# A change to a kernel

A Trainium2 kernel in Tile for eight cores. Each change is traced through the code before it is run; then its result is given, and at the end why.

## The inputs

From the reference program:

~~~python
kernel_name = 'mk_flamingo_gated_d1_seqx_r4_610644'
~~~

The reference program's inputs, by name, type and shape, before any split over the cores:

~~~text
x: bfloat16 [1, 2048, 256]
ctx_1024: bfloat16 [1, 1601, 256]
g_xattn: bfloat16 [1]
g_ffn: bfloat16 [1]
L0_xattn_Wq: bfloat16 [256, 32]
L0_xattn_bq: bfloat16 [32]
L0_xattn_Wk: bfloat16 [256, 32]
L0_xattn_bk: bfloat16 [32]
L0_xattn_Wv: bfloat16 [256, 32]
L0_xattn_bv: bfloat16 [32]
L0_xattn_Wo: bfloat16 [32, 256]
L0_xattn_bo: bfloat16 [256]
L0_ffn_router_w: bfloat16 [256, 8]
L0_ffn_router_b: bfloat16 [8]
L0_ffn_w1: bfloat16 [8, 256, 1024]
L0_ffn_b1: bfloat16 [8, 1024]
L0_ffn_w2: bfloat16 [8, 1024, 256]
L0_ffn_b2: bfloat16 [8, 256]
~~~

## The kernel

This version passes the check below.

~~~python
import concourse.bass as bass
import concourse.tile as tile
from concourse import mybir
from concourse.masks import make_identity
from concourse.kernels.custom_comms.mesh import tile_mesh_allgather_device, tile_mesh_alltoall_device
F32 = mybir.dt.float32
BF16 = mybir.dt.bfloat16
ACTF = mybir.ActivationFunctionType
ALU = mybir.AluOpType
AX = mybir.AxisListType
ENG = mybir.EngineType
S = 2048
SK = 1601
D = 256
NT = 13
E = 8
DFF = 1024
TOPK = 512
SCALE = 1.0 / (32.0 ** 0.5)
GROUPS = [list(range(8))]
NPASS = 6
LOCAL = 577
KW = [128, 128, 128, 128, 65, 128]
KWJ = [128, 128, 128, 128, 65] + [128] * 8
def input_shard_spec():
    return {"x": (None, ("core_a", "core_b", "hbm"), None)}
def kernel(tc, ins, outs):
    nc = tc.nc
    out = outs[0]
    ins = {k: v[:] for k, v in ins.items()}
    x = ins["x"][0]
    ctx = ins["ctx_1024"][0]
    with tc.sbuf_pool(name="const", bufs=1) as cp, \
            tc.sbuf_pool(name="work", bufs=2) as wp, \
            tc.manual_schedule(engines={ENG.PE, ENG.Activation, ENG.DVE, ENG.SP, ENG.Pool}):
        body(tc, nc, ins, out, x, ctx, cp, wp)
def body(tc, nc, ins, out, x, ctx, cp, wp):
    with tc.psum_pool(name="ps_h", bufs=2) as ps_h, \
            tc.psum_pool(name="ps_o", bufs=1) as ps_o, \
            tc.psum_pool(name="ps_m", bufs=1) as ps_m:
        x_sb = cp.tile([128, 2, D], BF16, name="x_sb")
        c_sb = cp.tile([128, 6, D], BF16, name="c_sb")
        wqkv = cp.tile([128, 3, 2, 32], BF16, name="wqkv")
        brow = cp.tile([1, 2, 32], BF16, name="brow")
        bvb = cp.tile([128, 32], BF16, name="bvb")
        wo = cp.tile([33, D], BF16, name="wo")
        gl = cp.tile([128, 2], BF16, name="gl")
        wr_b = cp.tile([128, 2, E], BF16, name="wr_b")
        rb_b = cp.tile([128, E], BF16, name="rb_b")
        b1n = cp.tile([64, 128], BF16, name="b1n")
        b2 = cp.tile([E, D], BF16, name="b2")
        warm = cp.tile([128, 1], F32, name="warm")
        dummy = cp.tile([128, 512], BF16, name="dummy")
        idb = cp.tile([128, 128], BF16, name="idb")
        make_identity(nc, idb[:])
        nc.gpsimd.dma_start(out=brow[:, 0], in_=ins["L0_xattn_bq"].unsqueeze(0))
        nc.gpsimd.dma_start(out=brow[:, 1], in_=ins["L0_xattn_bk"].unsqueeze(0))
        nc.vector.memset(warm[:], 0.0)
        nc.vector.memset(dummy[:], 0.0)
        wqa = cp.tile([128, 2, 2, 4, 32], BF16, name="wqa")
        nc.vector.memset(wqa[:], 0.0)
        rows = cp.tile([1, 6, 4, 32], BF16, name="rows")
        nc.vector.memset(rows[:], 0.0)
        for hh in range(4):
            nc.vector.memset(rows[:, hh, :, 1 + 4 * hh:5 + 4 * hh], 1.0)
        nc.vector.memset(rows[:, 5, :, 0:1], 1.0)
        ones = cp.tile([128, 128], BF16, name="ones")
        nc.vector.memset(ones[:], 1.0)
        va = cp.tile([128, 5, 8, 5], BF16, name="va")
        nc.vector.memset(va[:], 1.0)
        kvo = cp.tile([128, 168], BF16, name="kvo")
        nc.vector.memset(kvo[:, 128:168], 1.0)
        kvg = cp.tile([128, 8, 168], BF16, name="kvg")
        nc.scalar.dma_start(out=wqkv[:, 0], in_=ins["L0_xattn_Wq"].rearrange("(k p) c -> p k c", p=128))
        nc.scalar.dma_start(out=wqkv[:, 1], in_=ins["L0_xattn_Wk"].rearrange("(k p) c -> p k c", p=128))
        nc.scalar.activation(warm[:], warm[:], ACTF.Exp)
        nc.sync.dma_start(out=x_sb[:, 0], in_=x[0:128])
        nc.sync.dma_start(out=c_sb[:, 0:4], in_=ctx[0:512].rearrange("(t p) d -> p t d", p=128))
        nc.scalar.dma_start(out=wqkv[:, 2], in_=ins["L0_xattn_Wv"].rearrange("(k p) c -> p k c", p=128))
        nc.scalar.dma_start(out=bvb[:], in_=ins["L0_xattn_bv"].partition_broadcast(128))
        pid = nc.sync.partition_id()
        nc.sync.dma_start(out=c_sb[:, 5], in_=ctx[bass.ds(pid * 128 + LOCAL, 128)])
        nc.sync.dma_start(out=c_sb[0:65, 4], in_=ctx[512:LOCAL])
        nc.sync.dma_start(out=x_sb[:, 1], in_=x[128:256])
        w1 = [cp.tile([128, 2, DFF], BF16, name=f"w1_{e}") for e in range(E)]
        w2 = [cp.tile([128, 8, D], BF16, name=f"w2_{e}") for e in range(E)]
        def load_w1(e):
            nc.sync.dma_start(out=w1[e][:], in_=ins["L0_ffn_w1"][e].rearrange("(k p) f -> p k f", p=128))
        nc.sync.dma_start(out=b1n[:], in_=ins["L0_ffn_b1"].rearrange("e (f p) -> (e f) p", p=128))
        nc.sync.dma_start(out=wo[0:32], in_=ins["L0_xattn_Wo"])
        nc.sync.dma_start(out=wo[32:33], in_=ins["L0_xattn_bo"].unsqueeze(0))
        nc.sync.dma_start(out=gl[:, 0:1], in_=ins["g_xattn"].partition_broadcast(128))
        load_w1(0)
        nc.sync.dma_start(out=gl[:, 1:2], in_=ins["g_ffn"].partition_broadcast(128))
        nc.sync.dma_start(out=wr_b[:], in_=ins["L0_ffn_router_w"].rearrange("(k p) e -> p k e", p=128))
        nc.sync.dma_start(out=rb_b[:], in_=ins["L0_ffn_router_b"].partition_broadcast(128))
        nc.sync.dma_start(out=b2[:], in_=ins["L0_ffn_b2"])
        for e in range(1, E):
            load_w1(e)
        for e in range(E):
            nc.sync.dma_start(out=w2[e][:], in_=ins["L0_ffn_w2"][e].rearrange("(f p) d -> p f d", p=128))
        mhalf = cp.tile([128, 1], F32, name="mhalf")
        nc.gpsimd.memset(mhalf[:], -0.5)
        idf = cp.tile([128, 128], F32, name="idf")
        dsel = cp.tile([128, 16], BF16, name="dsel")
        dth = cp.tile([128, 16], F32, name="dth")
        thm = cp.tile([128, 1], F32, name="thm")
        dc = cp.tile([128, NPASS], F32, name="dc")
        thr = cp.tile([128, NPASS + 1], F32, name="thr")
        io16 = cp.tile([128, 16], F32, name="io16")
        mean_w = cp.tile([128, 128], F32, name="mean_w")
        ots = [cp.tile([33, 128], BF16, name=f"ot{t}") for t in range(2)]
        def late_constants():
            make_identity(nc, idf[:])
            nc.gpsimd.iota(io16[:], [[1, 16]], base=1, channel_multiplier=0, allow_small_or_imprecise_dtypes=True)
            nc.gpsimd.memset(mean_w[:], 1.0 / D)
            for t in range(2):
                nc.gpsimd.memset(ots[t][32:33], 1.0)
        def search_constants():
            with nc.allow_low_precision("0 and 1"):
                nc.vector.tensor_reduce(dsel[:], idb[:].rearrange("p (r n) -> p n r", n=16), AX.X, ALU.add)
            nc.vector.tensor_tensor(dth[:], dsel[:], io16[:], ALU.mult)
            nc.vector.tensor_reduce(thm[:], dth[:], AX.X, ALU.add)
            for i in range(NPASS):
                d = (17.0 ** -(i + 2) if i + 1 < NPASS else 0.0) - 17.0 ** -(i + 1)
                nc.vector.tensor_scalar(dc[:, i:i + 1], thm[:], d, None, ALU.mult)
            nc.vector.tensor_scalar(thr[:, 0:1], thm[:], 1.0 / 17.0, None, ALU.mult)
        def stats(src):
            st = wp.tile([128, 6], F32, name="st", tag="st")
            mv = wp.tile([128, 2], F32, name="mv", tag="mv")
            nc.vector.bn_stats(st[:], src)
            nc.vector.bn_aggr(mv[:], st[:])
            rs = wp.tile([128, 1], F32, name="rs", tag="rs")
            ve = wp.tile([128, 1], F32, name="ve", tag="ve")
            nc.vector.tensor_scalar(ve[:], mv[:, 1:2], 1e-5, None, ALU.add)
            nc.gpsimd.tensor_tensor(rs[:], ve[:], mhalf[:], ALU.pow)
            return mv, rs
        cols = cp.tile([128, 6], F32, name="cols")
        xnt = cp.tile([128, 2, 2, 128], BF16, name="xnt")
        qbd = [cp.tile([128, 4, 128], BF16, name=f"qbd{t}") for t in range(2)]
        def qnorm(t):
            mv, rs = stats(x_sb[:, t])
            xn = wp.tile([128, D], BF16, name="xn", tag="xn")
            nc.vector.tensor_scalar(xn[:], x_sb[:, t], mv[:, 0:1], rs[:, 0:1], ALU.subtract, ALU.mult)
            return xn
        def qtr(t, xn):
            pxt = ps_m.tile([128, 2, 128], BF16, name="pxt", tag="m")
            for k in range(2):
                nc.tensor.transpose(pxt[:, k], xn[:, k * 128:(k + 1) * 128], idb[:])
            nc.vector.tensor_copy(xnt[:, t], pxt[:])
        def qproj(t):
            pq = ps_m.tile([128, 128], F32, name="pq", tag="m")
            for k in range(2):
                nc.tensor.matmul(pq[:], lhsT=wqa[:, 0, k].rearrange("p g r -> p (g r)"), rhs=xnt[:, t, k], start=k == 0, stop=k == 1)
            nc.vector.scalar_tensor_tensor(
                qbd[t][:], pq[:].unsqueeze(1).to_broadcast([128, 4, 128]), cols[:, 4:5],
                cols[:, 0:4].unsqueeze(2).to_broadcast([128, 4, 128]), ALU.add, ALU.mult)
        ct = [cp.tile([128, 6, 128], BF16, name=f"ct{k}") for k in range(2)]
        kt = cp.tile([128, LOCAL], BF16, name="kt")
        ctf = [c[:].rearrange("p t q -> p (t q)") for c in ct]
        def kv_tr(pool, tag, js, act=False):
            n = len(js)
            w = sum(KW[j] for j in js)
            ptr = pool.tile([128, 2, n * 128], BF16, name="ptr", tag=tag)
            for i, j in enumerate(js):
                for k in range(2):
                    nc.tensor.transpose(ptr[:, k, i * 128:i * 128 + KW[j]], c_sb[0:KW[j], j, k * 128:(k + 1) * 128], idb[0:KW[j], 0:KW[j]])
            o = js[0] * 128
            if act:
                nc.vector.tensor_copy(ctf[0][:, o:o + w], ptr[:, 0, 0:w])
                nc.scalar.copy(ctf[1][:, o:o + w], ptr[:, 1, 0:w])
            else:
                for k in range(2):
                    nc.vector.tensor_copy(ctf[k][:, o:o + w], ptr[:, k, 0:w])
        def kv_k(pool, tag, js, dst, act=False):
            w = sum(KW[j] for j in js)
            o = js[0] * 128
            pk = pool.tile([128, w], F32, name="pk", tag=tag)
            for k in range(2):
                nc.tensor.matmul(pk[:], lhsT=wqa[:, 1, k].rearrange("p g r -> p (g r)"), rhs=ctf[k][:, o:o + w], start=k == 0, stop=k == 1)
            if act:
                nc.scalar.activation(dst, pk[:], ACTF.Identity, bias=cols[:, 5:6])
            else:
                nc.vector.tensor_scalar(dst, pk[:], cols[:, 5:6], None, ALU.add)
        def kv_v(pool, tag, js, dst):
            n = len(js)
            w = KW[js[0]]
            pv = pool.tile([128, n, 32], F32, name="pv", tag=tag)
            for i, j in enumerate(js):
                for k in range(2):
                    nc.tensor.matmul(pv[0:w, i], lhsT=ct[k][:, j, 0:w], rhs=wqkv[:, 2, k], start=k == 0, stop=k == 1)
            nc.vector.tensor_tensor(
                dst, pv[0:w, 0:n].rearrange("p t (h d) -> p t h d", h=8),
                bvb[0:w].rearrange("p (h d) -> p h d", h=8).unsqueeze(1).to_broadcast([w, n, 8, 4]), ALU.add)
        def ktile(j):
            return kt[:, j * 128:j * 128 + KWJ[j]] if j < 5 else kvg[:, j - 5, 0:128]
        def vtile(j, h):
            return va[0:KWJ[j], j, h] if j < 5 else kvg[:, j - 5, 128 + 5 * h:133 + 5 * h]
        x1 = cp.tile([128, 2, D], F32, name="x1")
        p_all = cp.tile([128, 2, E], F32, name="p_all")
        xtb = cp.tile([128, 2, 2, 128], BF16, name="xtb")
        tg = cp.tile([128, 2], F32, name="tg")
        wr = cp.tile([128, 2, E], F32, name="wr")
        rb = cp.tile([128, E], F32, name="rb")
        b1c = cp.tile([128, 64], F32, name="b1c")
        def scores(ps_s, t, j):
            w = KWJ[j]
            s = ps_s.tile([128, 2, 512], F32, name="s", tag="s")
            for half in range(2):
                g = 32 * (2 * (j % 2) + half)
                nc.tensor.matmul(s[0:w, half], lhsT=ktile(j)[g:g + 17],
                                 rhs=qbd[t][g:g + 17].rearrange("p h q -> p (h q)"), start=True, stop=True)
            ex = wp.tile([128, 8, 128], BF16, name="ex", tag="ex", bufs=3)
            nc.scalar.activation(ex[0:w].rearrange("p h q -> p (h q)"), s[0:w].rearrange("p a b -> p (a b)"), ACTF.Exp, scale=SCALE)
            return ex
        def av(o, ex, j):
            w = KWJ[j]
            for h in range(8):
                nc.tensor.matmul(o[:, h], lhsT=ex[0:w, h], rhs=vtile(j, h), start=(j == 0 and h == 0),
                                 stop=(j == NT - 1 and h == 7), skip_group_check=True)
        def post(t, o):
            r = wp.tile([128, 8], F32, name="r", tag="r")
            nc.vector.reciprocal(r[:], o[:, :, 4])
            on = wp.tile([128, 8, 4], BF16, name="on", tag="on")
            nc.vector.tensor_tensor(on[:], o[:, :, 0:4], r[:].unsqueeze(2).to_broadcast([128, 8, 4]), ALU.mult)
            yield
            pt = ps_m.tile([32, 128], BF16, name="pt", tag="m")
            nc.tensor.transpose(pt[:], on[:].rearrange("p h d -> p (h d)"), idb[:])
            nc.vector.tensor_copy(ots[t][0:32], pt[:])
            yield
            pp = ps_m.tile([128, D], F32, name="pp", tag="m")
            nc.tensor.matmul(pp[:], lhsT=ots[t][:], rhs=wo[:], start=True, stop=True)
            nc.vector.scalar_tensor_tensor(x1[:, t], pp[:], tg[:, 0:1], x_sb[:, t], ALU.mult, ALU.add)
            mv, rs = stats(x1[:, t])
            yield
            px = ps_m.tile([128, 2, 128], F32, name="px", tag="m")
            for k in range(2):
                nc.tensor.transpose(px[:, k], x1[:, t, k * 128:(k + 1) * 128], idf[:])
            xtf = wp.tile([128, 2, 128], F32, name="xtf", tag="xtf")
            nc.vector.tensor_copy(xtf[:], px[:])
            xb = wp.tile([128, D], BF16, name="xb", tag="xb")
            nc.vector.tensor_scalar(xb[:], x1[:, t], mv[:, 0:1], rs[:, 0:1], ALU.subtract, ALU.mult)
            yield
            pl = ps_m.tile([128, E], F32, name="pl", tag="m")
            for k in range(2):
                nc.tensor.matmul(pl[:], lhsT=xtf[:, k], rhs=wr[:, k], start=k == 0, stop=k == 1)
            pxb = ps_o.tile([128, 2, 128], BF16, name="pxb", tag="o") if t == 1 else ps_h.tile([128, 2, 128], BF16, name="pxb", tag="h")
            for k in range(2):
                nc.tensor.transpose(pxb[:, k], xb[:, k * 128:(k + 1) * 128], idb[:])
            lg = wp.tile([128, E], F32, name="lg", tag="lg")
            nc.vector.scalar_tensor_tensor(lg[:], pl[:], rs[:, 0:1], rb[:], ALU.mult, ALU.add)
            nm = wp.tile([128, 1], F32, name="nm", tag="nm")
            nc.vector.tensor_reduce(nm[:], lg[:], AX.X, ALU.max, negate=True)
            ss = wp.tile([128, 1], F32, name="ss", tag="ss")
            nc.scalar.activation(lg[:], lg[:], ACTF.Exp, bias=nm[:], accum_out=ss[:])
            nc.vector.tensor_copy(xtb[:, t], pxb[:])
            rr = wp.tile([128, 1], F32, name="rr", tag="rr")
            nc.vector.reciprocal(rr[:], ss[:])
            nc.vector.tensor_scalar(p_all[:, t], lg[:], rr[:], None, ALU.mult)
        h1 = {}
        todo1 = [(t, g) for t in range(2) for g in range(16)]
        cnt = [0]
        def bank(name):
            cnt[0] += 1
            if ps_y is None or cnt[0] % 2:
                return ps_h.tile([128, 512], F32, name=name, tag="h")
            return ps_y.tile([128, 512], F32, name=name, tag="y")
        ps_y = None
        def mm1(eng, hbank=False):
            if not todo1:
                return
            t, g = todo1.pop(0)
            e, fq = divmod(g, 2)
            if fq == 0:
                h1[t, e] = cp.tile([128, 8, 128], BF16, name=f"h1_{t}_{e}")
            ht = h1[t, e]
            ph = (ps_h.tile([128, 512], F32, name="ph", tag="h") if hbank else bank("ph"))[:].rearrange("p (a b) -> p a b", a=4)
            for i in range(4):
                f = fq * 4 + i
                for k in range(2):
                    nc.tensor.matmul(ph[:, i], lhsT=w1[e][:, k, f * 128:(f + 1) * 128], rhs=xtb[:, t, k], start=k == 0, stop=k == 1)
            b = b1c[:, g * 4:g * 4 + 4]
            if eng == "v":
                hu = wp.tile([128, 4, 128], BF16, name="hu", tag="hu", bufs=2)
                nc.vector.tensor_tensor(hu[:], ph, b[:].unsqueeze(2).to_broadcast([128, 4, 128]), ALU.add)
                nc.vector.tensor_scalar(ht[:, fq * 4:fq * 4 + 4], hu[:], 0.0, None, ALU.max)
            else:
                for i in range(4):
                    nc.scalar.activation(ht[:, fq * 4 + i], ph[:, i], ACTF.Relu, bias=b[:, i:i + 1])
        def wcopy(i):
            for par in range(2):
                nc.vector.tensor_copy(wqa[:, i, :, 2 * par:2 * par + 2, 1:17],
                                      wqkv[:, i].rearrange("p k (h c) -> p k h c", h=2))
        mv, rs = stats(x_sb[:, 0])
        wcopy(0)
        wcopy(1)
        xn0 = wp.tile([128, D], BF16, name="xn", tag="xn")
        nc.vector.tensor_scalar(xn0[:], x_sb[:, 0], mv[:, 0:1], rs[:, 0:1], ALU.subtract, ALU.mult)
        for i in range(2):
            for par in range(2):
                nc.vector.tensor_copy(rows[:, 4 + i, 2 * par:2 * par + 2, 1:17], brow[:, i].rearrange("o (h c) -> o h c", h=2))
        with tc.psum_pool(name="ps_s", bufs=2) as ps_s:
            pd = ps_s.tile([128, 512], F32, name="pd", tag="s")
            for i in range(7):
                nc.tensor.matmul(pd[:], lhsT=dummy[:, 0:128], rhs=dummy[:], start=True, stop=True)
            loc = list(range(4))
            kv_tr(ps_h, "h", loc, act=True)
            qtr(0, xn0)
            pcol = ps_o.tile([128, 6], F32, name="pcol", tag="o")
            for c in range(6):
                nc.tensor.matmul(pcol[:, c:c + 1], lhsT=rows[:, c].rearrange("o g r -> o (g r)"), rhs=ones[0:1, 0:1], start=True, stop=True)
            nc.vector.tensor_copy(cols[:], pcol[:])
            qproj(0)
            kv_tr(ps_h, "h", [5])
            kv_k(ps_s, "s", loc, kt[:, 0:512], act=True)
            kv_k(ps_h, "h", [5], kvo[:, 0:128])
            seq = [(t, j) for t in range(2) for j in range(NT)]
            exs = {0: scores(ps_s, 0, 0), 1: scores(ps_s, 0, 1)}
            kv_v(ps_o, "o", [5], kvo[:, 128:168].rearrange("p (t h d) -> p t h d", t=1, h=8)[:, :, :, 0:4])
            tile_mesh_allgather_device(tc, kvg[:], kvo[:], "R p f -> S p R f", replica_groups=GROUPS)
            late_constants()
            o = {}
            kv_v(ps_m, "m", loc, va[:, 0:4, :, 0:4])
            gen = None
            for n, (t, j) in enumerate(seq):
                if n + 2 < len(seq):
                    exs[n + 2] = scores(ps_s, *seq[n + 2])
                if j == 0:
                    o[t] = ps_o.tile([128, 8, 5], F32, name="o", tag="o")
                av(o[t], exs.pop(n), j)
                if n == 0:
                    kv_tr(ps_h, "h", [4])
                if n == 1:
                    kv_k(ps_h, "h", [4], kt[:, 512:LOCAL])
                    kv_v(ps_m, "m", [4], va[0:65, 4:5, :, 0:4])
                    xn1 = qnorm(1)
                if n == 5:
                    qtr(1, xn1)
                if n == 6:
                    qproj(1)
                if n == 8:
                    nc.vector.tensor_copy(wr[:], wr_b[:])
                    pcs = ps_m.tile([128, E], F32, name="pcs", tag="m")
                    for k in range(2):
                        nc.tensor.matmul(pcs[:], lhsT=mean_w[:], rhs=wr[:, k], start=k == 0, stop=k == 1)
                    nc.vector.tensor_tensor(wr[:], wr[:], pcs[:].unsqueeze(1).to_broadcast([128, 2, E]), ALU.subtract)
                    search_constants()
                    nc.vector.tensor_copy(rb[:], rb_b[:])
                    pb1 = ps_m.tile([128, 64], BF16, name="pb1", tag="m")
                    nc.tensor.transpose(pb1[:], b1n[:], idb[0:64, 0:64])
                    nc.vector.tensor_copy(b1c[:], pb1[:])
                if n == 9:
                    nc.scalar.activation(tg[:], gl[:], ACTF.Tanh)
                if n == 12:
                    gen = post(0, o[0])
                    next(gen)
                if n in (13, 14, 17, 18):
                    next(gen, None)
                if n == 18:
                    for eng in "vavav":
                        mm1(eng)
                if n > 18:
                    mm1("v")
                    if n % 2:
                        mm1("a")
        gt = cp.tile([128, 2, E], F32, name="gt")
        y = cp.tile([128, 2, D], BF16, name="y")
        with tc.psum_pool(name="ps_y", bufs=4, reuse_waits="tile") as ps_y:
            def mm2(t, e):
                py = (ps_y.tile([128, 512], F32, name="py", tag="y") if t == 0 or e >= 4 else ps_h.tile([128, 512], F32, name="py", tag="h"))[:].rearrange("p (a b) -> p a b", a=2)
                (pys if t == 0 else pyb).append(py)
                for i in range(2):
                    for f in range(8):
                        nc.tensor.matmul(py[:, i], lhsT=h1[t, e + i][:, f], rhs=w2[e + i][:, f], start=f == 0, stop=f == 7)
                        if f % 4 == 3:
                            yield
            def mm2h(c):
                for q in range(2):
                    py = (ps_h.tile([128, 512], F32, name="py", tag="h") if c == 0 else ps_y.tile([128, 512], F32, name="py", tag="y"))[:].rearrange("p (a b) -> p a b", a=4)
                    pyb.append(py)
                    for i in range(4):
                        e = 4 * q + i
                        for f in range(8):
                            nc.tensor.matmul(py[:, i], lhsT=h1[1, e][:, f], rhs=w2[e][:, f, c * 128:(c + 1) * 128], start=f == 0, stop=f == 7)
            def gateh(c):
                cs = slice(c * 128, (c + 1) * 128)
                for e in range(E):
                    py = pyb[2 * c + e // 4][:, e % 4]
                    nc.vector.scalar_tensor_tensor(x1[:, 1, cs] if e < 7 else yb[c][:], py, gt[:, 1, e:e + 1], x1[:, 1, cs], ALU.mult, ALU.add)
            yb = [cp.tile([128, 128], BF16, name=f"yb{c}") for c in range(2)]
            def quanta():
                for e in (0, 2):
                    yield from mm2(0, e)
            work2 = quanta()
            def fill(n):
                for _ in range(n):
                    if len(todo1) > 16:
                        mm1("a", hbank=True)
                    else:
                        next(work2, None)
            pyb = []
            def gate(t, e, py):
                for i in range(2):
                    nc.vector.scalar_tensor_tensor(x1[:, t] if e + i < 7 else y[:, t], py[:, i], gt[:, t, e + i:e + i + 1], x1[:, t], ALU.mult, ALU.add)
            pys = []
            for k, _ in enumerate(post(1, o[1])):
                fill((1, 1, 2, 2, 1)[k])
            ev = cp.tile([128, 8, 2], F32, name="ev")
            tile_mesh_alltoall_device(tc, ev[:], p_all[:], "R p t S -> S p R t", replica_groups=GROUPS)
            while len(pys) < 2 or len(todo1) > 16:
                fill(1)
            for _ in work2:
                pass
            evr = cp.tile([128, 2, 8, 16], F32, name="evr")
            nc.vector.tensor_copy(evr[:], ev[:].rearrange("p r t -> p t r").unsqueeze(3).to_broadcast([128, 2, 8, 16]))
            mm1("a")
            mm1("v")
            pvl = ps_m.tile([128, 2, 128], F32, name="pvl", tag="m")
            for t in range(2):
                nc.tensor.matmul(pvl[:, t], lhsT=evr[:, t].rearrange("p r n -> p (r n)"), rhs=idf[:], start=True, stop=True)
            for i in range(NPASS):
                cm = wp.tile([128, 256], BF16, name="cm", tag="cm")
                cn = wp.tile([128, 1], BF16, name="cn", tag="cn")
                with nc.allow_low_precision("counts up to 256 are exact in bf16"):
                    nc.vector.tensor_scalar(cm[:], pvl[:].rearrange("p a b -> p (a b)"), thr[:, i:i + 1], None, ALU.is_ge, ALU.add, accum_out=cn[:])
                u = wp.tile([128, 1], F32, name="u", tag="u")
                nc.vector.tensor_tensor(u[:], thr[:, i:i + 1], dc[:, i:i + 1], ALU.add)
                pc = ps_o.tile([128, 16], F32, name="pc", tag="o")
                if i in (1, 3, 5):
                    mm1("v")
                mm1("a")
                if i in (0, 2, 4):
                    mm1("a")
                nc.tensor.matmul(pc[:], lhsT=cn[:].to_broadcast([128, 128]), rhs=dsel[:], start=True, stop=True)
                ok = wp.tile([128, 16], F32, name="ok", tag="ok")
                nk = wp.tile([128, 1], F32, name="nk", tag="nk")
                nc.vector.tensor_scalar(ok[:], pc[:], float(TOPK) - 0.5, None, ALU.is_ge, ALU.add, accum_out=nk[:])
                nc.vector.scalar_tensor_tensor(thr[:, i + 1:i + 2], nk[:], 17.0 ** -(i + 1), u[:], ALU.mult, ALU.add)
            mine = thr[:, NPASS:NPASS + 1]
            tha = cp.tile([128, 8, 1], F32, name="tha")
            tile_mesh_allgather_device(tc, tha[:], mine, "R p f -> S p R f", replica_groups=GROUPS)
            while todo1:
                mm1("av"[len(todo1) % 2], hbank=True)
            for _ in mm2(0, 4):
                pass
            nc.vector.tensor_tensor(gt[:], p_all[:], tha[:].rearrange("p a b -> p (b a)").unsqueeze(1).to_broadcast([128, 2, E]), ALU.is_ge)
            nc.vector.scalar_tensor_tensor(gt[:], gt[:], tg[:, 1:2], p_all[:], ALU.mult, ALU.mult)
            def bias2a(t):
                pg = ps_m.tile([E, 128], F32, name="pg", tag="m")
                nc.tensor.transpose(pg[:], gt[:, t], idf[:])
                gtt = wp.tile([E, 128], BF16, name="gtt", tag="gtt")
                nc.vector.tensor_copy(gtt[:], pg[:])
                return gtt
            def bias2b(t, gtt):
                pb = ps_m.tile([128, D], F32, name="pb", tag="m")
                nc.tensor.matmul(pb[:], lhsT=gtt[:], rhs=b2[:], start=True, stop=True)
                nc.vector.tensor_tensor(x1[:, t], x1[:, t], pb[:], ALU.add)
            ya = cp.tile([128, 8, D], BF16, name="ya")
            yc = [cp.tile([128, 8, 128], BF16, name=f"yc{c}") for c in range(2)]
            ov = out[0].rearrange("(r t p) d -> t p r d", p=128, t=2)
            gtts = [bias2a(t) for t in range(2)]
            for t in range(2):
                bias2b(t, gtts[t])
            for _ in mm2(0, 6):
                pass
            for i, e in enumerate(range(0, E, 2)):
                gate(0, e, pys[i])
            tile_mesh_allgather_device(tc, ya[:], y[:, 0], "R p d -> S p R d", replica_groups=GROUPS)
            nc.sync.dma_start(out=ov[0], in_=ya[:])
            for c in range(2):
                mm2h(c)
                gateh(c)
                tile_mesh_allgather_device(tc, yc[c][:], yb[c][:], "R p d -> S p R d", replica_groups=GROUPS)
                nc.sync.dma_start(out=ov[1][:, :, c * 128:(c + 1) * 128], in_=yc[c][:])
~~~

## The check

Each version is built for the chip and then run in the instruction-level simulator with its race detector on. The run must end, and the outputs must be finite and agree with the reference within bounds. A version can fail by a data race, a semaphore race, a deadlock, NaN or inf, wrong values, a read of memory that it has not written, or a refusal by the build. The simulator fills memory that was never written with NaN and refuses most reads of bytes that still belong to an earlier tile. Tile gives a tile its slot at its first write; tiles of one tag take their slots in the order in which the code first writes them, while other ready work may be reordered; a deadlock over slots is found when the kernel is built. The race detector takes semaphore waits and drains, with what follows from them, as order. Queue order serves between TensorE's matmuls and transposes, except in the row-tile case below; on another engine it does not order a compute instruction's write after an earlier compute instruction's read, whatever the distance. It also counts as data races, when nothing orders them, two engines on one PSUM bank and 32-partition quadrant, reads included; two matmuls from different row tiles of one tiling mode into one bank and quadrant; and two Pool instructions in which different Q7 cores both read or both write the same 16 partitions, the cores being counted from each operand's start partition. A wait on an engine's compute instruction covers its earlier compute instructions. Most reads of SBUF or PSUM bytes last written under another tensor's name are refused, padding included.

## Change 1, to the kernel above

~~~diff
--- before.py
+++ after.py
@@ -90,11 +90,11 @@
         nc.sync.dma_start(out=wo[0:32], in_=ins["L0_xattn_Wo"])
         nc.sync.dma_start(out=wo[32:33], in_=ins["L0_xattn_bo"].unsqueeze(0))
         nc.sync.dma_start(out=gl[:, 0:1], in_=ins["g_xattn"].partition_broadcast(128))
-        load_w1(0)
         nc.sync.dma_start(out=gl[:, 1:2], in_=ins["g_ffn"].partition_broadcast(128))
         nc.sync.dma_start(out=wr_b[:], in_=ins["L0_ffn_router_w"].rearrange("(k p) e -> p k e", p=128))
         nc.sync.dma_start(out=rb_b[:], in_=ins["L0_ffn_router_b"].partition_broadcast(128))
         nc.sync.dma_start(out=b2[:], in_=ins["L0_ffn_b2"])
+        load_w1(0)
         for e in range(1, E):
             load_w1(e)
         for e in range(E):
@@ -262,7 +262,9 @@
         cnt = [0]
         def bank(name):
             cnt[0] += 1
-            if ps_y is None or cnt[0] % 2:
+            if ps_y is None:
+                return (ps_m if cnt[0] % 3 == 0 else ps_h).tile([128, 512], F32, name=name, tag="m" if cnt[0] % 3 == 0 else "h")
+            if cnt[0] % 2:
                 return ps_h.tile([128, 512], F32, name=name, tag="h")
             return ps_y.tile([128, 512], F32, name=name, tag="y")
         ps_y = None
@@ -338,54 +340,55 @@
                     qtr(1, xn1)
                 if n == 6:
                     qproj(1)
-                if n == 8:
+                if n == 7:
                     nc.vector.tensor_copy(wr[:], wr_b[:])
+                    nc.vector.tensor_copy(rb[:], rb_b[:])
+                    search_constants()
+                if n == 9:
                     pcs = ps_m.tile([128, E], F32, name="pcs", tag="m")
                     for k in range(2):
                         nc.tensor.matmul(pcs[:], lhsT=mean_w[:], rhs=wr[:, k], start=k == 0, stop=k == 1)
                     nc.vector.tensor_tensor(wr[:], wr[:], pcs[:].unsqueeze(1).to_broadcast([128, 2, E]), ALU.subtract)
-                    search_constants()
-                    nc.vector.tensor_copy(rb[:], rb_b[:])
                     pb1 = ps_m.tile([128, 64], BF16, name="pb1", tag="m")
                     nc.tensor.transpose(pb1[:], b1n[:], idb[0:64, 0:64])
                     nc.vector.tensor_copy(b1c[:], pb1[:])
-                if n == 9:
+                if n == 10:
                     nc.scalar.activation(tg[:], gl[:], ACTF.Tanh)
                 if n == 12:
                     gen = post(0, o[0])
                     next(gen)
-                if n in (13, 14, 17, 18):
+                if n in (13, 14, 15, 16):
                     next(gen, None)
-                if n == 18:
+                if n == 16:
                     for eng in "vavav":
                         mm1(eng)
-                if n > 18:
+                if n > 16 and len(todo1) > 17:
                     mm1("v")
-                    if n % 2:
+                    if n % 3 == 1:
                         mm1("a")
         gt = cp.tile([128, 2, E], F32, name="gt")
         y = cp.tile([128, 2, D], BF16, name="y")
         with tc.psum_pool(name="ps_y", bufs=4, reuse_waits="tile") as ps_y:
             def mm2(t, e):
                 py = (ps_y.tile([128, 512], F32, name="py", tag="y") if t == 0 or e >= 4 else ps_h.tile([128, 512], F32, name="py", tag="h"))[:].rearrange("p (a b) -> p a b", a=2)
-                (pys if t == 0 else pyb).append(py)
+                pys.append(py)
                 for i in range(2):
                     for f in range(8):
                         nc.tensor.matmul(py[:, i], lhsT=h1[t, e + i][:, f], rhs=w2[e + i][:, f], start=f == 0, stop=f == 7)
                         if f % 4 == 3:
                             yield
             def mm2h(c):
-                for q in range(2):
+                for e0, ne in ((0, 4), (4, 4)) if c == 0 else ((0, 4), (4, 2), (6, 2)):
                     py = (ps_h.tile([128, 512], F32, name="py", tag="h") if c == 0 else ps_y.tile([128, 512], F32, name="py", tag="y"))[:].rearrange("p (a b) -> p a b", a=4)
-                    pyb.append(py)
-                    for i in range(4):
-                        e = 4 * q + i
+                    for i in range(ne):
+                        e = e0 + i
+                        pyb[c, e] = py[:, i]
                         for f in range(8):
                             nc.tensor.matmul(py[:, i], lhsT=h1[1, e][:, f], rhs=w2[e][:, f, c * 128:(c + 1) * 128], start=f == 0, stop=f == 7)
             def gateh(c):
                 cs = slice(c * 128, (c + 1) * 128)
                 for e in range(E):
-                    py = pyb[2 * c + e // 4][:, e % 4]
+                    py = pyb[c, e]
                     nc.vector.scalar_tensor_tensor(x1[:, 1, cs] if e < 7 else yb[c][:], py, gt[:, 1, e:e + 1], x1[:, 1, cs], ALU.mult, ALU.add)
             yb = [cp.tile([128, 128], BF16, name=f"yb{c}") for c in range(2)]
             def quanta():
@@ -398,7 +401,7 @@
                         mm1("a", hbank=True)
                     else:
                         next(work2, None)
-            pyb = []
+            pyb = {}
             def gate(t, e, py):
                 for i in range(2):
                     nc.vector.scalar_tensor_tensor(x1[:, t] if e + i < 7 else y[:, t], py[:, i], gt[:, t, e + i:e + i + 1], x1[:, t], ALU.mult, ALU.add)
~~~

### Trace

1. Hunks in order.
- `load_w1(0)` moves on the SP queue from before the `gl[:, 1:2]` load to after the `b2` load.
- `bank`: while `ps_y is None`, every third call takes a `[128, 512]` F32 tile from `ps_m` tag "m" instead of `ps_h`.
- Loop: the `wr` and `rb` copies and `search_constants()` move to n == 7, `pcs` and `pb1` to n == 9, and tanh to n == 10. The `post(0)` steps move to 13 to 16, the first `mm1` calls to n == 16, and the later ones are limited by `len(todo1) > 17`.
- `mm2` always appends to `pys`.
- `mm2h` fills `pyb`, now a dict; for c == 1 it uses three `ps_y` tiles of 4, 2 and 2 experts. `gateh` reads `pyb[c, e]`.

2. The moved load. `w1[0]` has its own `cp` tile, written only by this DMA and first read by `mm1` at n == 16. No slot is shared. The reader waits on the DMA's own completion, which Tile derives from the tile access. Only the arrival time changes.

3. Space for `bank`. A `[128, 512]` F32 tile is 2,048 bytes per partition, exactly one bank. `ps_m` with `bufs=1` is already padded to one bank. During the loop the banks are `ps_h` 2, `ps_o` 1, `ps_m` 1 and `ps_s` 2 x 2 = 4, total 8. The matmul output still stays in one bank, as the Trainium skill's PSUM page demands.

4. Count of `mm1` in the loop. `todo1` starts at 32. n=16: five calls, 27 left (the `n > 16` branch is not taken). n=17: 26. n=18: 25. n=19: v and a (19 % 3 == 1), 23. n=20: 22. n=21: 21. n=22: v and a, 19. n=23: 18. n=24: 17. n=25: `17 > 17` is false. So 15 calls are made, `cnt[0]` is 15, and entry (0, 15) remains. The earlier code made 16 calls and left 16.

5. Is (0, 15) ever done before `mm2(0, 6)` reads `h1[0, 7]`? At the first yield of `post(1)`, `fill(1)` sees 17 > 16 and runs `mm1("a", hbank=True)`. That pops (0, 15), with e=7 and fq=1. `h1[0, 7]` was created by (0, 14), the 15th call in the loop, so `h1[t, e]` exists. `mm2(0, 6)` comes after the threshold exchange. The tile is complete by then.

6. The fills. Counts 1, 1, 2, 2 over the four yields give one `mm1` and five quanta. `mm2` yields four times, so the fifth quantum enters `mm2(0, 2)` and `len(pys)` is 2. The `while` ends at once, and `for _ in work2` drains the rest. The fifth entry of the tuple is never used, since `post` has four yields.

7. Does `mm1` at n == 16 read `xtb[:, 0]` before it is written? `post(0)` is advanced at 12 (on), 13 (ots), 14 (x1, stats), 15 (xb) and 16, where the last segment runs to its end: `nc.vector.tensor_copy(xtb[:, t], pxb[:])`. The `mm1` block follows in the code. `b1c` is written at n == 9. Both reads have writers earlier in the trace.

8. Moved constants. `search_constants()` at n == 7 reads `idb` (made at the start) and `io16`, which `late_constants()` writes before the loop. `wr` is copied at 7 and centred at 9 by `pcs`, then read by `post(0)` at 16. `rb` is copied at 7 and read at 16. `tg` is written at 10; its first read is the `pp` step at 14. `thr[:, 0:1]` and `dc` are read much later. Each read still finds its bytes under the right name.

9. Can `ps_m` with one slot lock up? At n == 16 `pl` holds the slot until the `lg` instruction on VectorE, which precedes the `mm1` calls. cnt 3 (v), 6 (v), 9 (a), 12 (v) and 15 (v) take `ps_m`. Each earlier holder has its reader already written: `hu` for "v", four Relu activations for "a". At cnt 9 the PE waits for the VectorE read of cnt 6; at cnt 12 it waits for the four ScalarE reads. After cnt 15, `pt` of `post(1)` waits for `hu`. All waits point backwards in program order, and the engines are scheduled manually, so no cycle forms.

10. Could `bank` reach for `ps_m` while `pvl` holds it through all six passes? `with tc.psum_pool(name="ps_y", ...) as ps_y` rebinds the closure's variable, so `ps_y is None` is false from there on. Calls then go only to `ps_h` and `ps_y`. That suspicion ends on the rebinding.

11. PSUM conflicts. The slot handover in `ps_m` makes the next PE write wait for the last VectorE or ScalarE read of that bank, and the next reader waits for the PE. The `mm1` matmuls use K=128, so no row tiling is added to that bank. Groups in it run one after the other, each with start and stop, so a `first_mm` that clears the bank's bits cuts no open group (Trainium skill, PSUM page).

12. Changed parity after the loop. Calls 16 to 29 follow: 2 plus 6 x 2 = 14. Even counts go to `ps_y`: 16, 18, ..., 28, seven tiles, as before (18 to 30). Two of the four `ps_y` slots hold `pys[0:2]`; the seven pass through the others, each read by ScalarE or VectorE right after its matmuls. 16 - 14 = 2 entries remain for the `while todo1` loop on `ps_h`. `mm2(0, 4)` and `mm2(0, 6)` then take two slots.

13. `mm2h(1)`. Its three tiles come after all eight `gate(0, ...)` instructions in the code, so the four slots holding `pys` are released by earlier instructions; three of four are needed. Indices: the first tile has e 0 to 3, the second e 4 and 5 at i 0 and 1, the third e 6 and 7. `pyb[c, e]` has all 16 keys; `gateh` reads only columns written, never the unused half of the small tiles. For c == 0 two `ps_h` tiles carry e 0 to 3 and 4 to 7, the same mapping as before.

14. `pys.append(py)` for all t: `mm2` is called only with t=0 (e 0, 2, 4, 6), so `pys` has four entries in the order that `gate` expects. `pys` and `pyb` are bound before the generators first run.

15. Forecast. The arithmetic is unchanged; what moves is order, bank choice and, for some `mm1` items, the engine. The riskiest access is the new `ph` in the single `ps_m` slot, closed by the `hu` or Relu reader written before the next "m" tile. The leftover (0, 15) entry is closed by the `len(todo1) > 16` test in `fill`. No fault was found, so a pass is expected; what remains open is the unprinted meaning of `reuse_waits="tile"`.

Verdict before the run: it passes the check (chance of passing: 88 in 100).

### Result

The version passed the check.

## Why change 1 passed

A near version read memory that it had not written, or went out of bounds:

~~~text
concourse.bass_interp.WorkerFailure: Worker process crashed during simulation: 1 (exit code 1), 2 (exit code 1), 3 (exit code 1), 4 (exit code 1), 5 (exit code 1), 6 (exit code 1), 7 (exit code 1), 8 (exit code 1)
Worker 1 raised RuntimeError: Attempt to read data for sbuf tensor xtb_222 (id: 62) accessed memory that's uninitialized
(The other workers' errors are in this exception's `raised`, and on stderr.)
~~~

From that version to this one:

~~~diff
--- before.py
+++ after.py
@@ -363,5 +363,5 @@
                     for eng in "vavav":
                         mm1(eng)
-                if n > 16:
+                if n > 16 and len(todo1) > 17:
                     mm1("v")
                     if n % 3 == 1:
~~~

The place most likely to break is the end of the loop, where `mm1` could pop a work item with t=1 too early. `todo1` lists 16 items with t=0, then 16 with t=1, and `mm1` reads `xtb[:, t]`. `xtb[:, 1]` is first written by the last segment of `post(1, o[1])`, which runs only after the loop.

With `if n > 16 and len(todo1) > 17:` the list goes 32 to 27 at n == 16, then 26, 25, 23, 22, 21, 19, 18, 17 for n = 17 to 24, and stays 17 at n == 25. That is 15 calls. The most a trip can pop is two from 18, which leaves 16, so (1, 0) cannot be reached in the loop. `fill` takes (0, 15) under `len(todo1) > 16`.

Without the test, n == 25 runs too: its "v" pops (0, 15), and since 25 % 3 == 1 its "a" pops (1, 0), the 17th call, which reads `xtb[:, 1]` unwritten. This matches the message on `xtb_222`. The message names no instruction, but only `mm1` reads `xtb`, the t=0 items read `xtb[:, 0]` after its write at n == 16, and the other t=1 items are popped after `post(1, o[1])` has ended, so (1, 0) is the reader.

The rule comes from the code and the message: most first reads, such as this matmul's of `xtb[:, 1]`, need an earlier write.

On a chip. No chip run of this version is shown, and a pass in the simulator leaves that open.

The trace in hindsight. The forecast was right. Step 4 decided it: 15 calls, 17 entries left, and `17 > 17` false at n == 25. Recounted, this holds, as do the 14 later `bank` calls and the two entries left in step 12. Step 7 checked the writer of `xtb[:, 0]` only, and no step asked whether (1, 0) could be popped before `xtb[:, 1]` is written; the count in step 4 answers that without saying so. The doubt over `reuse_waits="tile"` left in step 15, which rested on unprinted meaning, caused no failure in this run.

To carry over. When a change alters how many items a loop takes from a work list, count the pops to the last trip and check that no item is taken before the code that writes its input, here `xtb[:, 1]`.
